# A change to a kernel

A Trainium2 kernel in raw Bass. Each change is traced through the code before it is run; then its result is given, and at the end why.

## The inputs

From the reference program:

~~~python
kernel_name = 'mk_adj_preln_d2_adj_r2_5f3689'
~~~

The reference program's inputs, by name, type and shape:

~~~text
x: float32 [4096, 128]
adj: float32 [4096, 4096]
L0_gnn_weight: float32 [128, 128]
L0_gnn_bias: float32 [128]
L1_gnn_context: float32 [4096, 256]
L1_gnn_W_common: float32 [128, 256]
L1_gnn_w_left: float32 [128]
L1_gnn_b_left: float32 []
L1_gnn_w_right: float32 [128]
L1_gnn_b_right: float32 []
~~~

## The kernel

This version passes the check below. Parts that the changes do not touch are left out, as marked.

~~~python
import math
from contextlib import ExitStack
import concourse.bass as bass
from concourse import mybir
F32 = mybir.dt.float32
F16 = mybir.dt.float16
BF16 = mybir.dt.bfloat16
I8 = mybir.dt.int8
ALU = mybir.AluOpType
ACT = mybir.ActivationFunctionType
AX_X = mybir.AxisListType.X
RMAX = bass.bass_isa.ReduceOp.max
P = 128
Q = 32
NQ = P // Q
L = 4
CH = L * P
XSLOTS = 4
HB = 2
# ... lines 20 to 22 left out
BESIDE = 8
LOW, HIGH = range(NQ // 2), range(NQ // 2, NQ)
MIN_NORM2 = 1e-30
MAX_NORM = 1.0 - 1e-5
ARTANH_RIM = 6.103033822758835
ARTANH_CLIP = 1.0 - 1e-7
LN_EPS = 1e-5
SLOPE = 0.2
SCALE = 4096.0
class Steps:
    def __init__(self, eng, sem, base=0):
        self.eng, self.sem, self.base, self.n = eng, sem, base, 0
    def __call__(self, ins):
        self.n += 1
        ins.then_inc(self.sem, 1)
        self.eng.wait_ge(self.sem, self.base + self.n)
def bass_two_graph_layers(nc, x, adj, weight, bias, context, w_common, w_left, b_left, w_right, b_right, out):
    N, D = x.shape
    C = context.shape[1]
    NK = N // P
    NC = N // CH
# ... lines 44 to 46 left out
    with ExitStack() as ctx:
        def sb(name, shape, dt):
            return ctx.enter_context(nc.sbuf_tensor(name, shape, dt))
        def sem(name):
            return ctx.enter_context(nc.semaphore(name))
        mask = sb("mask", [P, NC, NK, CH], I8)
        h2_room = sb("h2_room", [P, NK * D * 4], I8)
        XT_BYTES = NK * D * 4
        phase_1_bytes = XT_BYTES + XSLOTS * CH * L * 4 + TSLOTS * CH * 4
        phase_2_bytes = 2 * NK * GW * 2 + 3 * 2 * L * CH * 2
        room = sb("room", [P, max(phase_1_bytes, phase_2_bytes) + CH * 4], I8)
        relu_u = sb("relu_u", [P, L, D], F32)
        xk = sb("xk", [P, L, D], F32)
        ident = sb("ident", [P, P], F32)
        r_col = sb("r_col", [P, NK], F32)
        factors = sb("factors", [P, 4, NK], F32)
        a_col, b_col, s1_col, s0_col = (factors[:, n, :] for n in range(4))
        post = sb("post", [P, 64], F32)
# ... lines 65 to 71 stand in the diff
            n = 1
            for s in shape:
                n *= s
            v = tensor[:, offset:offset + n * size].bitcast(dt)
            if len(shape) == 2:
                v = v.rearrange("p (a b) -> p a b", a=shape[0])
            if len(shape) == 3:
                v = v.rearrange("p (a b c) -> p a b c", a=shape[0], b=shape[1])
            return v
        o = 0
        xt = view(room, o, [NK, D], F32)
        o += NK * D * 4
        loaded = view(room, o, [XSLOTS, L * NQ, L * Q], F32)
        o += XSLOTS * CH * L * 4
        turned = view(room, o, [TSLOTS, CH], F32)
        o = room.shape[1] - CH * 4
        support_T = view(room, o, [CH], F32)
# ... lines 89 to 93 left out
        G = [None, None]
# ... lines 95 to 101 left out
        summed = view(h2_room, o, [L, GW], F32)
        o += L * GW * 4
        neg_part = view(h2_room, o, [2, GW], F32)
        o += 2 * GW * 4
        y = view(h2_room, o, [L, D], F32)
        o += L * D * 4
        x1k = view(h2_room, o, [L, D], F32)
        nl = [nl_even, relu_u[:].rearrange("p l d -> p (l d)")]
        scratch = mask[:, :, :, :].rearrange("p c k i -> p (c k i)")
        place = [NC * NK * CH]
        for n, slots in enumerate((pos, neg, pos, neg)):
            slots.append(view(scratch, n * L * CH * 2, [L, CH], BF16))
        def tmp(shape):
            n = 4
            for d in shape:
                n *= d
# ... lines 118 to 132 stand in the diff
        ps_hT = [ps[:, 0, :], ps[:, 1, :]]
# ... lines 134 to 139 stand in the diff
        adj_in = [sem(f"adj_loaded_{s}") for s in range(XSLOTS)]
        block_turned, block_multiplied, half_signed = sem("block_turned"), sem("block_multiplied"), sem("half_signed")
        dve_step, pool_step, weight_heads, weights_summed = (sem("dve_step"), sem("pool_step"), sem("weight_heads"),
# ... lines 143 to 148 left out
        hT_turned, hT_copied, h_squared = sem("hT_turned"), sem("hT_copied"), sem("h_squared")
        mx_done, mx_squared, mx_copied = sem("mx_done"), sem("mx_squared"), sem("mx_copied")
        roots_asked, roots_done = sem("roots_asked"), sem("roots_done")
# ... lines 152 to 166 stand in the diff
        edges_ready, signs_ready, compared, coded = (sem("edges_ready"), sem("signs_ready"), sem("compared"),
                                                     sem("coded"))
        parts_ready, parts_used = sem("parts_ready"), sem("parts_used")
# ... lines 170 to 173 left out
        def nodes(t):
            return t.rearrange("(s b l q) d -> s b q l d", b=NQ, l=L, q=Q)
        x_n, out_n = nodes(x), nodes(out)
        x_l, cx_l = (t.rearrange("(s b l q) d -> l b q s d", b=NQ, l=L, q=Q) for t in (x, context))
        adj_n = adj.rearrange("(s r p) (g b j) -> s g b p r j", r=CH // Q, p=Q, b=NQ, j=L * Q)
        def pick(view_, c):
            if isinstance(c, int):
# ... lines 181 to 184 left out
        def chunked(eng, chunk):
            chunk(0, 0)
            chunk(1, 1)
            with eng.Fori(1, NC // 2) as pair:
                chunk(pair * 2, 0)
                chunk(pair * 2 + 1, 1)
# ... lines 191 to 200 left out
        def by_l(t, l, j=None):
            v = t.rearrange("p (s l) d -> p l s d", l=L)[:, l]
            return v if j is None else v[:, j * L:(j + 1) * L]
# ... lines 204 to 212 left out
        def _(sp):
            def load_nodes(t, src, into, blocks):
                for l in range(L):
                    for b in blocks:
                        sp.dma_start(by_l(t, l)[b * Q:(b + 1) * Q], src[l, b]).then_inc(into[l], 16)
            load_nodes(x_in, x_l, x_in_sem, LOW)
            def store_x1(p):
                sp.wait_ge(x1_ready, p + 1)
                os = pick(out_n, p)
                for b in range(NQ):
                    sp.dma_start(os[b], xk[b * Q:(b + 1) * Q]).then_inc(x1_stored, 16)
            def load_x(p):
                if not (isinstance(p, int) and p == 0):
                    sp.wait_ge(x1_stored, p * (16 * NQ))
                    sp.wait_ge(h2_ready, p)
                xs = pick(x_n, p)
                for b in range(NQ):
                    sp.dma_start(xk[b * Q:(b + 1) * Q], xs[b]).then_inc(xk_loaded, 16)
            def load(c, _):
                rows = pick(adj_n, c)
# ... lines 233 to 246 stand in the diff
                                          nl_dram[bass.ds(c * L, L)]).rearrange("(a l) p -> a (l p)", a=1)
                             .broadcast_to([P, CH])).then_inc(nl_loaded[parity], 16)
            chunked(sp, load)
            sp.wait_ge(nl_stored, 16)
            sp.wait_ge(block_turned, NC * NK - (XSLOTS - 1) * L)
# ... lines 252 to 254 left out
            def rows_out(p):
                os = pick(out_n, p)
                for b in range(NQ):
                    sp.dma_start(x1k[b * Q:(b + 1) * Q], os[b]).then_inc(x1_loaded, 16)
                sp.wait_ge(y_ready, p + 1)
                for b in range(NQ):
                    sp.dma_start(os[b], y[b * Q:(b + 1) * Q]).then_inc(out_stored, 16)
# ... lines 262 to 267 left out
            sp.wait_ge(x1_stored, NC * 16 * NQ)
            sp.wait_ge(rest_ready, NK)
            sp.wait_ge(rest0_ready, NC)
            with sp.Fori(1, NC // 2) as pair:
# ... lines 272 to 274 left out
            for b in range(NQ):
                sp.dma_start(x1k[b * Q:(b + 1) * Q], out_n[NC - 1, b]).then_inc(x1_loaded, 16)
            for l in range(0, L, 2):
                sp.wait_ge(y_ready, NC + l // 2)
                for b in range(NQ):
                    sp.dma_start(out_n[NC - 1, b][:, l:l + 2], y[b * Q:(b + 1) * Q, l:l + 2]).then_inc(out_stored, 16)
# ... lines 281 to 287 stand in the diff
            nc.gpsimd.memset(powers[:, L:2 * L], 0.5).then_inc(powers_made, 1)
            nc.gpsimd.memset(ident[:], 0.0).then_inc(zeroed, 1)
            pool.wait_ge(zeroed, 1)
            nc.gpsimd.affine_select(out=ident[:], in_=ident[:], compare_op=ALU.not_equal, fill=1.0, base=0,
                                    pattern=[[-1, P]], channel_multiplier=1).then_inc(ident_made, 1)
            pool.dma_start(Wc, w_common).then_inc(context_weights_in, 16)
            for n, w in enumerate((w_left, w_right)):
                pool.dma_start(wlr[:, n:n + 1], w.rearrange("(d a) -> d a", a=1)).then_inc(context_weights_in, 16)
            for n, w in enumerate((b_left, b_right)):
                pool.dma_start(wlr[:, 2 + n:3 + n], w.broadcast_to([P, 1])).then_inc(context_weights_in, 16)
            pool.wait_ge(powers_made, 1)
            inv_root, root = (powers[:, n:n + 1] for n in (0, L))
            def power(dst, src, exponent):
                n = src.shape[1]
                return nc.gpsimd.tensor_tensor(dst, src, exponent.broadcast_to([P, n]), ALU.pow)
            def square_h(u):
                l, j, ks = groups[u]
                pool.wait_ge(h_ready, L * (u + 1))
                nc.gpsimd.tensor_tensor(by_l(x_in, l, j), by_l(h, l, j), by_l(h, l, j), ALU.mult).then_inc(h_squared, 1)
            for l in range(L):
                pool.wait_ge(var0_ready, l + 1)
                power(cols_l(sv[:, 2, :], l), cols_l(sv[:, 0, :], l), inv_root).then_inc(rstd0_ready, 1)
                if l == 0:
                    pool.wait_ge(bias_summed, 1)
                    power(post[:, 1:2], post[:, 0:1], root)
                    power(post[:, 3:4], post[:, 0:1], inv_root).then_inc(bias_powers, 1)
                if 0 < l < L - 1:
                    square_h(l - 1)
            for u in range(NG + 1):
                if L - 2 <= u < NG:
                    square_h(u)
                if u >= 2 and u % 2 == 0:
                    l, j, ks = groups[u - 2]
                    pool.wait_ge(mx_copied, u - 1)
                    pool.wait_ge(h_squared, u - 1)
                    got = by_l(mx, l, j)[:, :, 0:D]
                    nc.gpsimd.tensor_tensor(by_l(h, l, j), got, got, ALU.mult).then_inc(mx_squared, 1)
# ... lines 325 to 400 stand in the diff
                scaled, head, rest = h2[:, place_of, :], G[0][:, ks, 0:D], G[0][:, ks, D:2 * D]
                pool.wait_ge(h2_ready, g + 1)
                if g:
                    pool.wait_ge(rest_ready, g * L)
                weight_0 = s0_col[:, ks].unsqueeze(2).broadcast_to([P, L, D])
                nc.gpsimd.tensor_tensor(scaled, h2[:, ks, :], weight_0, ALU.mult).then_inc(rest0_scaled, 1)
                nc.gpsimd.tensor_tensor(head, h2[:, ks, :], weight_0, ALU.mult).then_inc(head0_ready, 1)
                pool.wait_ge(rest0_scaled, g + 1)
# ... lines 409 to 417 stand in the diff
                if not (isinstance(c, int) and c == 0):
                    pool.wait_ge(out_stored, c * (16 * NQ))
                step(nc.gpsimd.tensor_tensor(y, summed[:, :, 0:D], summed[:, :, D:2 * D], ALU.add))
                ins = nc.gpsimd.tensor_tensor(y, y, post[:, 52:52 + L].unsqueeze(2).broadcast_to([P, L, D]), ALU.mult)
                ins.then_inc(summed_read, 1)
                pool.wait_ge(y_relu, c + 1)
                pool.wait_ge(x1_loaded, c * (16 * NQ) + 16 * NQ)
                nc.gpsimd.tensor_tensor(y, y, x1k, ALU.add).then_inc(y_ready, 1)
            last_steps(0, 0)
            last_steps(1, 1)
            with pool.Fori(1, NC // 2 - 1) as pair:
# ... lines 429 to 432 left out
        def _(pe):
# ... lines 434 to 469 left out
            def product(c, parity):
                number = isinstance(c, int)
# ... lines 472 to 483 left out
            def attend(c, parity):
                number = isinstance(c, int)
                for g in range(NC):
                    pe.wait_ge(parts_ready, c * NC + g + 1)
                    for t in range(L):
                        if g == 0 and not (number and c == 0):
                            pe.wait_ge(rows_taken, c * L + t - L + 1)
                        if g == 0 and number and c == 0:
                            if t == 0:
                                pe.wait_ge(weight_cols, 1)
                            if t == 2:
                                pe.wait_ge(sums_ready, NC)
                        for kk in range(L):
                            k = g * L + kk
                            if number and c == 0 and t == 0:
                                pe.wait_ge(rest_ready, k + 1)
                                pe.wait_ge(rest0_ready, g + 1)
                            for w, part in ((0, neg), (1, pos)):
                                mm = pe.matmul(ps[:, 2 * t + w, 0:GW], part[slot(c, g)][:, kk, t * P:(t + 1) * P],
                                               G[w][:, k, :], start=(k == 0), stop=(k == NK - 1))
                        if g == NC - 1:
                            mm.then_inc(rows_summed, 1)
                        elif t == L - 1:
                            mm.then_inc(parts_used, 1)
# ... lines 508 to 524 stand in the diff
                    act.wait_ge(mx_done, u - 1)
                nc.scalar.activation(hT[:, u % 2, :], ps_hT[u % 2], ACT.Copy).then_inc(hT_copied, 1)
            def copy_mx(u):
                l, j, ks = groups[u]
                act.wait_ge(mx_done, u + 1)
                nc.scalar.activation(by_l(mx, l, j).rearrange("p (n a) d -> p n a d", a=2), ps_mx[u % 2],
                                     ACT.Copy).then_inc(mx_copied, 1)
            for u, (l, j, ks) in enumerate(groups):
                act.wait_ge(affine_ready, l + 1)
                for k in ks:
                    nc.scalar.activation(h[:, k, :], x_in[:, k, :], ACT.Relu, bias=sv[:, 3, k:k + 1],
                                         scale=sv[:, 2, k:k + 1]).then_inc(h_ready, 1)
                if u == 0:
                    act.wait_ge(bias_powers, 1)
                    nc.scalar.activation(post[:, 2:3], post[:, 1:2], ACT.Tanh).then_inc(bias_tanh, 1)
# ... lines 540 to 550 left out
            for n, (asked, count, fn, row, rows, done) in enumerate((
# ... lines 552 to 557 left out
                if n == 0:
                    act.wait_ge(v_made, 1)
                    nc.scalar.activation(v_rows.rearrange("p a b -> p (a b)"), ps_v, ACT.Copy).then_inc(v_copied, 1)
# ... lines 561 to 568 left out
            def post_steps(p):
                row = p * L
                def copy():
                    act.wait_ge(block_multiplied, p * NK + NK)
                    if not (isinstance(p, int) and p == 0):
                        act.wait_ge(support_turned, p)
                    nc.scalar.activation(support_T[:], acc_of[0], ACT.Copy).then_inc(support_copied, 1)
                def squares():
                    act.wait_ge(relu_ready, p + 1)
                    nc.scalar.activation(sq1, support, ACT.Square).then_inc(u_squared, 1)
                    nc.scalar.activation(sq2, relu_u[:], ACT.Square).then_inc(relu_squared, 1)
                def tanh():
                    act.wait_ge(shrunk_ready, p + 1)
                    nc.scalar.activation(post[:, 28:32], post[:, 24:28], ACT.Tanh).then_inc(tanh_ready, 1)
                def normed():
                    act.wait_ge(norm2_ready, p + 1)
                    if isinstance(p, int) and p == NC - 1:
                        act.wait_ge(rest0_ready, 1)
                    for l in range(L):
                        dst = (h2[:, row + l, :] if isinstance(p, int) else
                               h2[:, bass.ds(row + l, 1), :].rearrange("p o d -> p (o d)"))
# ... lines 590 to 601 stand in the diff
                for half in range(TH):
                    act.wait_ge(block_turned, c * NK + HB * (half + 1))
                    slots = half % HALVES * HB
                    nc.scalar.activation(mc[:, half * HB:(half + 1) * HB, :], turned[:, slots:slots + HB, :],
                                         ACT.Sign).then_inc(half_signed, 1)
                    if number and c == 0:
                        for k in range(XT_AHEAD + half * HB, min(NK, XT_AHEAD + (half + 1) * HB)):
                            bias_part(k)
                    if half in steps:
                        steps[half]()
                    if half % HALVES == HALVES - 1:
                        tile = half // HALVES + XSLOTS
                        if tile < NC:
# ... lines 615 to 625 stand in the diff
                for k in range(g * L, g * L + L):
                    nc.scalar.activation(G[1][:, k, 0:D], h2[:, k, :], ACT.Copy,
                                         scale=s1_col[:, k:k + 1]).then_inc(head_ready, 1)
            def edges(c, parity):
                number = isinstance(c, int)
                mc = mask[:, c] if number else mask[:, bass.ds(c, 1)].rearrange("p o k i -> p (o k) i")
                for g in range(NC):
                    if number and c == 0 and g:
                        heads(g)
                    if number and c == 0:
                        if g >= 3:
                            act.wait_ge(parts_used, g - 2)
                    elif number and c == 1 and g < 2:
                        act.wait_ge(edges_ready, NC)
                    elif g == 3:
# ... lines 641 to 646 left out
                    if g == (1 if number else 2) and not (number and c == 0):
# ... lines 648 to 650 left out
                    ins = None
                    for kk in range(compared_by_dve(c, g), L):
                        k = g * L + kk
                        ins = nc.scalar.activation(pos[slot(c, g)][:, kk, :], nl[parity], ACT.Sign, scale=-1.0,
                                                   bias=r_col[:, k:k + 1])
                    if ins is not None:
# ... lines 657 to 665 stand in the diff
                act.wait_ge(summed_read, p + 1)
                nc.scalar.activation(y, y, ACT.Relu).then_inc(y_relu, 1)
            def scale_rows(p):
                for t in range(L):
                    act.wait_ge(rows_summed, p * L + t + 1)
                    if not (isinstance(p, int) and p == 0 and t < 2):
                        act.wait_ge(rows_taken, p * L + t - 1)
                    nc.scalar.activation(neg_part[:, t % 2, :], ps[:, 2 * t, 0:GW], ACT.Copy,
                                         scale=cols(b_col, p * L + t, 1)).then_inc(neg_scaled, 1)
            chunked(act, edges)
            scale_rows(NC - 1)
        @block.vector
        def _(dve):
            v = nc.vector
            step = Steps(dve, dve_step)
# ... lines 681 to 685 left out
            for l in range(L):
                dve.wait_ge(x_in_sem[l], 16 * NQ)
                ks = range(l, NK, L)
                for k in ks:
                    ins = v.bn_stats(stats0[:, k, :], x_in[:, k, :])
# ... lines 691 to 693 left out
                for k in ks:
                    ins = v.bn_aggr(mv0[:, k, :], stats0[:, k, :])
                step(ins)
                v.tensor_scalar(cols_l(sv[:, 0, :], l), by_l(mv0, l)[:, :, 1], LN_EPS, None, ALU.add).then_inc(
                    var0_ready, 1)
                if l == 1:
# ... lines 700 to 702 left out
                    v.tensor_scalar(hb_colv, b_colv, post[:, 4:5], None, ALU.mult).then_inc(bias_ready, 1)
                if l == 0:
# ... lines 705 to 707 left out
                    v.tensor_scalar(post[:, 0:1], post[:, 0:1], MIN_NORM2, None, ALU.max).then_inc(bias_summed, 1)
# ... lines 709 to 713 left out
            def turn_block(c, k):
                g, l = k // L, k % L
                if l == 0:
                    dve.wait_ge(adj_in[g % XSLOTS], c * (16 * NQ * NC // XSLOTS) + 16 * NQ * (g // XSLOTS + 1))
# ... lines 718 to 721 left out
                v.transpose(
                    turned[:, k % TSLOTS, :].rearrange("p (l b i) -> p b l i", l=L, b=NQ),
                    loaded[:, g % XSLOTS, :, l * Q:(l + 1) * Q].rearrange("p (b l) q -> p b l q", b=NQ)).then_inc(
                    block_turned, 1)
            for u in range(NG + 2):
                if u < NG:
                    l, j, ks = groups[u]
# ... lines 729 to 732 left out
                if u >= 2:
                    l, j, ks = groups[u - 2]
# ... lines 735 to 741 left out
                    ins = v.reduce_sum(cols_l(sv[:, 6, :], l, j), by_l(h, l, j), AX_X)
# ... lines 743 to 745 left out
            def artanh_over(n, inv, dst, cap, asked):
# ... lines 747 to 750 left out
                v.tensor_scalar(hi, p, -1.0, 1.0, ALU.mult, ALU.add).then_inc(act_asked, 1)
# ... lines 752 to 763 left out
            v.tensor_scalar(sv[:, 5:7, :], sv[:, 5:7, :], MIN_NORM2, None, ALU.max).then_inc(roots_asked, 1)
# ... lines 765 to 788 left out
            step(v.scalar_tensor_tensor(out=T1, in0=T2, scalar=2.0, in1=T1, op0=ALU.mult, op1=ALU.add))
            step(v.tensor_tensor(T2, B, B, ALU.mult))
            step(v.scalar_tensor_tensor(out=HN, in0=T2, scalar=b2, in1=T1, op0=ALU.mult, op1=ALU.add))
            v.tensor_scalar(HN, HN, MIN_NORM2, None, ALU.max).then_inc(roots_asked, 1)
            dve.wait_ge(roots_done, 2)
            step(v.reciprocal(sv[:, 24, :], HN))
            artanh_over(HN, sv[:, 24, :], T1, MAX_NORM, 3)
            v.tensor_tensor(T2, B, T1, ALU.mult)
            v.tensor_tensor(T1, A, T1, ALU.mult).then_inc(tangent_scales, 1)
            dve.wait_ge(tangent_scales, 1)
            def tangent(k):
# ... lines 800 to 813 stand in the diff
                    v.reduce_sum(post[:, 0:4], sq1, AX_X)
                def sums_relu():
# ... lines 816 to 838 stand in the diff
                    for l in ls:
                        ins = v.bn_stats(stats[:, l, :], xk[:, l, :])
                    if ls[-1] == L - 1:
                        chain(ins)
                def variance():
                    v.memset(post[:, 61:62], 0.0)
                    for l in range(L):
# ... lines 846 to 860 stand in the diff
                for k in range(NK):
                    if not (number and c == 0 and k < TSLOTS):
                        turn_block(c, k)
                    if number and c == 0:
# ... lines 865 to 871 stand in the diff
                    dve.wait_ge(block_multiplied, (NC - 1) * NK + NK // 2)
                    dve.wait_ge(nl_loaded[0], 16)
                else:
                    dve.wait_ge(edges_ready, c * NC + g + 1)
                for kk in range(compared_by_dve(c, g)):
                    k = g * L + kk
                    ins = v.tensor_scalar(pos[slot(c, g)][:, kk, :], nl[parity], r_col[:, k:k + 1], -1.0,
                                          ALU.is_le, ALU.add)
                ins.then_inc(compared, 1)
# ... lines 881 to 883 left out
            dve.wait_ge(factors_ready, 1)
            for w, s_col in ((0, s0_col), (1, s1_col)):
                ins = v.tensor_copy(G[w][:, :, 2 * D], s_col[:])
            ins.then_inc(weight_heads, 1)
            dve.wait_ge(weight_heads, 1)
            for w, s_col in ((0, s0_col), (1, s1_col)):
                ins = v.tensor_tensor(G[w][:, :, 2 * D + 1], s_col[:], G[w][:, :, 2 * D], ALU.subtract)
            ins.then_inc(weight_cols, 1)
            last.pop(0)()
            def rests(g, part):
                first = g * L + part * HB if g else 0
                for k in range(first, g * L + (part + 1) * HB) if g or part else ():
                    dve.wait_ge(head_ready, k + 1)
                    v.scalar_tensor_tensor(out=G[1][:, k, D:2 * D], in0=h2[:, k, :], scalar=s1_col[:, k:k + 1],
                                           in1=G[1][:, k, 0:D], op0=ALU.mult, op1=ALU.subtract).then_inc(
                        rest_ready, 1)
            def split(c, parity):
                number = isinstance(c, int)
# ... lines 902 to 906 left out
                for g in range(NC):
# ... lines 908 to 916 left out
                    v.tensor_tensor(pos_g, pos_g, neg_g, ALU.add).then_inc(coded, 1)
                    if not ahead:
                        rests(g, 1)
                    rows_at = 0 if number and c == 1 else 1
                    if ahead and g + 1 < NC and not rows_at <= g <= 1:
                        compare(c, parity, g + 1)
                    dve.wait_ge(coded, c * NC + g + 1)
# ... lines 924 to 930 stand in the diff
                    if ahead and g <= 1 and g >= rows_at:
                        compare(c, parity, g + 1)
            def take(p, t):
                if t == 0 and not (isinstance(p, int) and p == 0):
                    dve.wait_ge(summed_read, p)
                dve.wait_ge(neg_scaled, p * L + t + 1)
                v.scalar_tensor_tensor(out=summed[:, t, :], in0=ps[:, 2 * t + 1, 0:GW],
                                       scalar=cols(a_col, p * L + t, 1), in1=neg_part[:, t % 2, :],
                                       op0=ALU.mult, op1=ALU.add).then_inc(rows_taken, 1)
            def take_rows(p):
# ... lines 941 to 943 left out
                v.tensor_tensor(post[:, 56:60], summed[:, :, 2 * D], summed[:, :, 2 * D + 1], ALU.add).then_inc(
                    weights_summed, 1)
                dve.wait_ge(weights_summed, p + 1)
                v.reciprocal(post[:, 52:56], post[:, 56:60]).then_inc(recip_ready, 1)
            chunked(dve, split)
            final = Steps(dve, final_step)
            for l in range(0, L, 2):
                take(NC - 1, l)
                take(NC - 1, l + 1)
                if l == 0:
                    dve.wait_ge(out_stored, (NC - 1) * (16 * NQ))
                two = slice(l, l + 2)
# ... lines 956 to 959 left out
                for n in (l, l + 1):
                    ins = v.tensor_scalar(y[:, n], y[:, n], post[:, 52 + n:53 + n], 0.0, ALU.mult, ALU.max)
                final(ins)
                dve.wait_ge(x1_loaded, NC * (16 * NQ))
                v.tensor_tensor(y[:, two], y[:, two], x1k[:, two], ALU.add).then_inc(y_ready, 1)
# ... lines 965 to 967 left out
def kernel(**inputs):
# ... lines 969 to 973 left out
    arrays, args = {}, []
    for name in _INS:
# ... lines 976 to 979 left out
        args.append(nc.dram_tensor(f"in_{name}_dram", a.shape, _mybir.dt.from_np(a.dtype), kind="ExternalInput").ap())
    for i, (shape, dtype) in enumerate(_OUTS):
        dt = _mybir.dt.from_np(_np.dtype(dtype))
        args.append(nc.dram_tensor(f"out_{i}_dram", shape, dt, kind="ExternalOutput").ap())
# ... lines 984 to 986 left out
~~~

## The check

Each version is built for the chip and then run in the instruction-level simulator with its race detector on. The run must end, and the outputs must be finite and agree with the reference within bounds. A version can fail by a data race, a semaphore race, a deadlock, NaN or inf, wrong values, a read of memory that it has not written, or a refusal by the build. The simulator fills memory that was never written with NaN and refuses most reads of bytes that still belong to an earlier tile.

## Change 1, to the kernel above

~~~diff
--- before.py
+++ after.py
@@ -65,7 +65,6 @@
         stats = sb("stats", [P, L, 6], F32)
         mv = sb("mv", [P, L, 2], F32)
         powers = sb("powers", [P, 2 * L], F32)
-        euler = sb("euler", [P, 1], F32)
         constants = sb("constants", [P, 3], F32)
         def view(tensor, offset, shape, dt):
             size = {F32: 4, F16: 2, BF16: 2}[dt]
@@ -118,15 +117,27 @@
             place[0] -= n
             assert place[0] >= NK * CH
             return view(scratch, place[0], shape, F32)
-        cx, v_rows, w_wide, lr, extreme = tmp([NK, C]), tmp([2, C]), tmp([2, P]), tmp([2, NK]), tmp([NK])
-        neg_l, wlr, Wc = tmp([NK]), tmp([4]), tmp([C])
+        cx = tmp([NK, C])
+        w_wide, Wc = tmp([2, P]), tmp([C])
         x_in, h, mx = tmp([NK, D]), tmp([NK, D]), tmp([NK, D + 1])
         W_in, WT, b_colv, hb_colv = tmp([D]), tmp([D + 1]), tmp([1]), tmp([1])
         bias_b, hb, b_sq = tmp([D]), tmp([D]), tmp([D])
         hT, fb = tmp([2, L * P]), tmp([XT_AHEAD, D])
         stats0, mv0 = tmp([NK, 6]), tmp([NK, 2])
         sv, table_cells = tmp([26, NK]), tmp([5])
-        products = x_in.rearrange("p k d -> p (k d)")[:, 0:BESIDE * C].rearrange("p (k c) -> p k c", c=C)
+        def products_in(t):
+            return t.rearrange("p k d -> p (k d)")[:, 0:BESIDE * C].rearrange("p (k c) -> p k c", c=C)
+        last_part = NK // BESIDE - 1
+        first_products, products = products_in(x_in), products_in(cx[:, last_part * BESIDE:, :])
+        spare_at = (NC - 2) * L * D * 4
+        def late(shape):
+            nonlocal spare_at
+            at = spare_at
+            spare_at += math.prod(shape) * 4
+            assert spare_at <= NK * D * 4
+            return view(h2_room, at, shape, F32)
+        v_rows, lr, extreme, neg_l = late([2, C]), late([2, NK]), late([2]), late([NK])
+        wlr, top_row = late([4]), late([P])
         ps = ctx.enter_context(nc.psum_tensor("ps", [P, 8, 512], F32))
         acc = [ps[:, 0, :], ps[:, 1, :]]
         support, sq1, sq2 = (ps[:, n, :].rearrange("p (l d) -> p l d", l=L) for n in (5, 6, 7))
@@ -134,6 +145,7 @@
         ps_mx = [ps[:, n:n + 2, 0:2 * (D + 1)].rearrange("p n (a d) -> p n a d", a=2) for n in (2, 6)]
         ps_v, ps_W = ps[:, 4, :], ps[:, 5, 0:P + 1]
         nl_dram = nc.dram_tensor("neg_left", (NK, P), F32, kind="Internal").ap()
+        top_dram = nc.dram_tensor("top_right", (P, 1), F32, kind="Internal").ap()
         weights_in, context_weights_in = sem("weights_in"), sem("context_weights_in")
         x_in_sem, cx_in = [sem(f"x_loaded_{l}") for l in range(L)], [sem(f"context_loaded_{l}") for l in range(L)]
         zeroed, ident_made, powers_made = sem("ident_zeroed"), sem("ident_made"), sem("powers_made")
@@ -152,15 +164,17 @@
         act_asked, act_done = sem("act_asked"), sem("act_done")
         tangent_scales, fb_ready, xt_ready = sem("tangent_scales"), sem("fb_ready"), sem("xt_ready")
         v_made, v_copied = sem("v_made"), sem("v_copied")
-        beside_step, rmax_all, nl_stored, factors_ready = (sem("beside_step"), sem("rmax_all"), sem("nl_stored"),
-                                                           sem("factors_ready"))
+        beside_step, nl_stored, factors_ready = sem("beside_step"), sem("nl_stored"), sem("factors_ready")
+        r_ready, top_ready = sem("r_ready"), sem("top_ready")
+        top_stored, top_loaded = sem("top_stored"), sem("top_loaded")
+        exponents_ready, exponentials_done = sem("exponents_ready"), sem("exponentials_done")
+        post_step = sem("post_step")
         support_copied, support_turned = sem("support_copied"), sem("support_turned")
         relu_ready, u_squared, relu_squared = sem("relu_ready"), sem("u_squared"), sem("relu_squared")
         sums_ready, norms_ready = sem("sums_ready"), sem("norms_ready")
         shrunk_ready, tanh_ready = sem("shrunk_ready"), sem("tanh_ready")
         xk_loaded, x1_ready, x1_stored = sem("xk_loaded"), sem("x1_ready"), sem("x1_stored")
-        var_ready, std_ready, norm2_ready, h2_ready = (sem("var_ready"), sem("std_ready"), sem("norm2_ready"),
-                                                       sem("h2_ready"))
+        var_ready, norm2_ready, h2_ready = sem("var_ready"), sem("norm2_ready"), sem("h2_ready")
         nl_loaded = [sem("nl_loaded_even"), sem("nl_loaded_odd")]
         weight_cols = sem("weight_cols")
         head_ready, rest_ready, rest0_ready = sem("head_ready"), sem("rest_ready"), sem("rest0_ready")
@@ -233,14 +247,15 @@
                 for g in range(NC):
                     if not (isinstance(c, int) and c == 0 and g < XSLOTS):
                         sp.wait_ge(block_turned, c * NK + L * (g - XSLOTS + 1))
-                    for b in LOW:
+                    first_tiles = isinstance(c, int) and c == 0 and g < XSLOTS
+                    for b in (0, 2, 1, 3) if first_tiles else LOW:
                         sp.dma_start(loaded[b * Q:(b + 1) * Q, g % XSLOTS], rows[g, b]).then_inc(
                             adj_in[g % XSLOTS], 16)
                     if isinstance(c, int) and c == 0 and g == XSLOTS - 1:
                         load_nodes(cx, cx_l, cx_in, range(NQ))
-                    if g == 1 and not (isinstance(c, int) and c < 2):
+                    if g == 4 and not (isinstance(c, int) and c < 2):
                         store_x1(c - 2)
-                    if g == 3 and not (isinstance(c, int) and c < 1):
+                    if g == 6 and not (isinstance(c, int) and c < 1):
                         load_x(c - 1)
             def neg_left_row(c, parity):
                 sp.dma_start(nl[parity], (nl_dram[c * L:(c + 1) * L] if isinstance(c, int) else
@@ -281,7 +296,6 @@
             sp.wait_ge(out_stored, (NC + 1) * 16 * NQ)
         @block.gpsimd
         def _(pool):
-            nc.gpsimd.memset(euler[:], math.e)
             for n, value in enumerate((SLOPE, SCALE, 0.0)):
                 nc.gpsimd.memset(constants[:, n:n + 1], value)
             nc.gpsimd.memset(powers[:, 0:L], -0.5)
@@ -325,76 +339,100 @@
             pool.wait_ge(context_weights_in, 16 * 5)
             nc.gpsimd.tensor_copy(w_wide, wlr[:, 0:2].unsqueeze(2).broadcast_to([P, 2, P])).then_inc(w_widened, 1)
             side, tt = Steps(pool, beside_step), nc.gpsimd.tensor_tensor
-            def left_or_right(w, part):
+            def product_of(w, part):
                 ks = slice(part * BESIDE, (part + 1) * BESIDE)
-                if w == 0 and part == 0:
-                    pool.wait_ge(v_copied, 1)
-                    pool.wait_ge(roots_asked, 1)
-                    for l in range(L):
-                        pool.wait_ge(cx_in[l], 16 * NQ)
-                side(nc.gpsimd.tensor_tensor(products, cx[:, ks, :],
-                                             v_rows[:, w, :].unsqueeze(1).broadcast_to([P, BESIDE, C]), ALU.mult))
+                room_of = first_products if part == last_part else products
+                side(tt(room_of, cx[:, ks, :], v_rows[:, w, :].unsqueeze(1).broadcast_to([P, BESIDE, C]), ALU.mult))
+            def sum_of(w, part):
+                ks = slice(part * BESIDE, (part + 1) * BESIDE)
+                room_of = first_products if part == last_part else products
                 n = C // 2
                 while n:
-                    dst = products[:, :, 0:n] if n > 1 else lr[:, w, ks].unsqueeze(2)
-                    side(nc.gpsimd.tensor_tensor(dst, products[:, :, 0:n], products[:, :, n:2 * n], ALU.add))
+                    dst = room_of[:, :, 0:n] if n > 1 else lr[:, w, ks].unsqueeze(2)
+                    side(tt(dst, room_of[:, :, 0:n], room_of[:, :, n:2 * n], ALU.add))
                     n //= 2
             def sums_and_rows():
-                side(tt(r_col[:], lr[:, 1, :], wlr[:, 3:4].broadcast_to([P, NK]), ALU.add))
+                tt(r_col[:], lr[:, 1, :], wlr[:, 3:4].broadcast_to([P, NK]), ALU.add).then_inc(r_ready, 1)
                 side(tt(lr[:, 0, :], lr[:, 0, :], wlr[:, 2:3].broadcast_to([P, NK]), ALU.add))
                 side(tt(neg_l, constants[:, 2:3].broadcast_to([P, NK]), lr[:, 0, :], ALU.subtract))
                 pool.dma_start(nl_dram.rearrange("k p -> p k"), neg_l, allow_slow_non_contiguous=True).then_inc(
                     nl_stored, 16)
-            def largest():
-                for k in range(1, NK):
-                    so_far = r_col[:, 0:1] if k == 1 else extreme[:, k % 2:k % 2 + 1]
-                    side(nc.gpsimd.tensor_scalar(extreme[:, 1 - k % 2:2 - k % 2], r_col[:, k:k + 1], so_far, None,
-                                                 ALU.max))
-                nc.gpsimd.partition_all_reduce(extreme[:, 2:3], extreme[:, NK % 2:NK % 2 + 1], P, RMAX).then_inc(
-                    rmax_all, 1)
-                pool.wait_ge(rmax_all, 1)
+            def store_largest():
+                pool.wait_ge(top_ready, 1)
+                pool.dma_start(top_dram, extreme[:, 0:1]).then_inc(top_stored, 16)
+            def everyones_largest():
+                pool.wait_ge(top_stored, 16)
+                pool.dma_start(top_row, top_dram.rearrange("p a -> a p").broadcast_to([P, P])).then_inc(top_loaded, 16)
             def exponents():
-                R = extreme[:, 2:3].broadcast_to([P, NK])
+                pool.wait_ge(top_ready, 2)
+                R = extreme[:, 1:2].broadcast_to([P, NK])
                 pool.wait_ge(nl_stored, 16)
                 side(tt(a_col, lr[:, 0, :], R, ALU.add))
                 side(tt(s1_col, r_col[:], R, ALU.subtract))
                 side(tt(b_col, a_col, constants[:, 0:1].broadcast_to([P, NK]), ALU.mult))
                 side(tt(s0_col, s1_col, constants[:, 0:1].broadcast_to([P, NK]), ALU.mult))
                 nc.gpsimd.tensor_scalar(lr[:, 0, :], a_col, 0.0, None, ALU.max)
-                side(nc.gpsimd.tensor_scalar(extreme, a_col, 0.0, SLOPE, ALU.min, ALU.mult))
-                side(tt(lr[:, 0, :], lr[:, 0, :], extreme, ALU.add))
-                side(tt(a_col, a_col, lr[:, 0, :], ALU.subtract))
-                side(tt(b_col, b_col, lr[:, 0, :], ALU.subtract))
-            def exponentials(n):
-                two = factors[:, 2 * n:2 * n + 2, :].rearrange("p a k -> p (a k)")
-                side(nc.gpsimd.tensor_tensor(two, euler[:].broadcast_to([P, 2 * NK]), two, ALU.pow))
-                if n == 1:
-                    nc.gpsimd.tensor_tensor(two, two, constants[:, 1:2].broadcast_to([P, 2 * NK]), ALU.mult).then_inc(
-                        factors_ready, 1)
-            parts = [(left_or_right, (w, part)) for w in range(2) for part in range(NK // BESIDE)]
-            parts += [(sums_and_rows, ()), (largest, ()), (exponents, ()), (exponentials, (0,)),
-                      (exponentials, (1,))]
-            def beside(n=1):
-                for _ in range(n):
-                    if parts:
-                        f, args = parts.pop(0)
-                        f(*args)
+                side(nc.gpsimd.tensor_scalar(neg_l, a_col, 0.0, SLOPE, ALU.min, ALU.mult))
+                side(tt(lr[:, 0, :], lr[:, 0, :], neg_l, ALU.add))
+                tt(a_col, a_col, lr[:, 0, :], ALU.subtract).then_inc(exponents_ready, 1)
+                tt(b_col, b_col, lr[:, 0, :], ALU.subtract).then_inc(exponents_ready, 1)
+            def scaled_weights():
+                pool.wait_ge(exponentials_done, 1)
+                two = factors[:, 2:4, :].rearrange("p a k -> p (a k)")
+                tt(two, two, constants[:, 1:2].broadcast_to([P, 2 * NK]), ALU.mult).then_inc(factors_ready, 1)
+            part_order = [last_part] + list(range(last_part))
+            turns = [(w, part) for part in part_order for w in range(2)]
+            def beside(n):
+                w, part = turns[n // 2] if n < 2 * len(turns) else (None, None)
+                if part is not None:
+                    product_of(w, part) if n % 2 == 0 else sum_of(w, part)
+                elif n == 2 * len(turns):
+                    sums_and_rows()
+                elif n == 2 * len(turns) + 1:
+                    store_largest()
+                elif n == 2 * len(turns) + 2:
+                    everyones_largest()
+                elif n == 2 * len(turns) + 3:
+                    exponents()
+            def shrink(p):
+                UI, RN, F, VN = (post[:, a:a + L] for a in (8, 12, 20, 24))
+                pool.wait_ge(sums_ready, p + 1)
+                chain = Steps(pool, post_step, p * POOL_POST)
+                chain(tt(post[:, 8:16], post[:, 0:8], powers[:], ALU.pow))
+                chain(nc.gpsimd.tensor_scalar(F, UI, ARTANH_RIM, 1.0, ALU.mult, ALU.min))
+                tt(VN, F, RN, ALU.mult).then_inc(shrunk_ready, 1)
+                chain(tt(post[:, 16:20], post[:, 4:8], powers[:, 0:L], ALU.pow))
+            def residual(p):
+                INV, TH_, TF, CO = (post[:, a:a + L] for a in (16, 28, 32, 56))
+                pool.wait_ge(tanh_ready, p + 1)
+                chain = Steps(pool, post_step, p * POOL_POST + 3)
+                chain(nc.gpsimd.tensor_scalar(TF, TH_, MAX_NORM, None, ALU.min))
+                chain(tt(CO, TF, INV, ALU.mult))
+                chain(tt(relu_u[:], relu_u[:], CO.unsqueeze(2).broadcast_to([P, L, D]), ALU.mult))
+                pool.wait_ge(xk_loaded, p * (16 * NQ) + 16 * NQ)
+                tt(xk[:], relu_u[:], xk[:], ALU.add).then_inc(x1_ready, 1)
+            def affine(p):
+                pool.wait_ge(var_ready, p + 1)
+                chain = Steps(pool, post_step, p * POOL_POST + 6)
+                nc.gpsimd.tensor_scalar(post[:, 44:48], mv[:, :, 0], -1.0, None, ALU.mult)
+                chain(tt(post[:, 48:52], post[:, 40:44], powers[:, 0:L], ALU.pow))
+                tt(post[:, 36:40], post[:, 44:48], post[:, 48:52], ALU.mult).then_inc(norm2_ready, 1)
+            POOL_POST = 7
+            pool.wait_ge(v_copied, 1)
+            for l in range(L):
+                pool.wait_ge(cx_in[l], 16 * NQ)
             pool.wait_ge(xt_ready, NK)
-            beside()
-            def norms(p):
-                pool.wait_ge(sums_ready, p + 1)
-                nc.gpsimd.tensor_tensor(post[:, 8:16], post[:, 0:8], powers[:], ALU.pow).then_inc(norms_ready, 1)
-            def inverse_std(p):
-                pool.wait_ge(var_ready, p + 1)
-                nc.gpsimd.tensor_tensor(post[:, 48:52], post[:, 40:44], powers[:, 0:L], ALU.pow).then_inc(std_ready, 1)
-            for p in range(5):
-                norms(p)
-                beside(2)
-                inverse_std(p)
-                beside()
-            with pool.Fori(5, NC - 1) as p:
-                norms(p)
-                inverse_std(p)
+            beside(0)
+            beside(1)
+            for p in range(NC - 1):
+                shrink(p)
+                beside(3 * p + 2)
+                if p == NC - 2:
+                    scaled_weights()
+                residual(p)
+                beside(3 * p + 3)
+                affine(p)
+                beside(3 * p + 4)
             pool.wait_ge(weight_cols, 1)
             for g in range(NC):
                 ks, place_of = (slice(n * L, n * L + L) for n in (g, (g - 1) % NC))
@@ -409,9 +447,11 @@
                 pool.wait_ge(head0_ready, g + 1)
                 nc.gpsimd.tensor_tensor(rest, scaled, head, ALU.subtract).then_inc(rest0_ready, 1)
                 if g == 1:
-                    norms(NC - 1)
+                    shrink(NC - 1)
+                if g == 2:
+                    residual(NC - 1)
                 if g == 4:
-                    inverse_std(NC - 1)
+                    affine(NC - 1)
             def last_steps(c, parity):
                 step = Steps(pool, pool_step, c)
                 pool.wait_ge(recip_ready, c + 1)
@@ -508,17 +548,18 @@
             chunked(pe, attend)
         @block.scalar
         def _(act):
+            def load_x_high(l):
+                for b in HIGH:
+                    act.dma_start(by_l(x_in, l)[b * Q:(b + 1) * Q], x_l[l, b]).then_inc(x_in_sem[l], 16)
+            load_x_high(0)
             act.dma_start(W_in, weight).then_inc(weights_in, 16)
             act.dma_start(b_colv, bias.rearrange("(d a) -> d a", a=1)).then_inc(weights_in, 16)
             act.dma_start(bias_b, bias.rearrange("(a d) -> a d", a=1).broadcast_to([P, D])).then_inc(weights_in, 16)
             def load_high(rows, g):
                 for b in HIGH:
                     act.dma_start(loaded[b * Q:(b + 1) * Q, g % XSLOTS], rows[g, b]).then_inc(adj_in[g % XSLOTS], 16)
-            for l in range(L):
-                for b in HIGH:
-                    act.dma_start(by_l(x_in, l)[b * Q:(b + 1) * Q], x_l[l, b]).then_inc(x_in_sem[l], 16)
-            for g in range(XSLOTS):
-                load_high(adj_n[0], g)
+            for l in range(1, L):
+                load_x_high(l)
             def copy_hT(u):
                 act.wait_ge(hT_turned, u + 1)
                 if u >= 2:
@@ -590,12 +631,19 @@
                         ins = nc.scalar.activation(dst, xk[:, l, :], ACT.Relu, bias=post[:, 36 + l:37 + l],
                                                    scale=post[:, 48 + l:49 + l])
                     ins.then_inc(h2_ready, 1)
-                return {0: copy, 4: squares, 8: tanh, 15: normed}
+                return copy, squares, tanh, normed
             acc_of = [None]
             def signs(c, parity):
                 number = isinstance(c, int)
                 acc_of[0] = acc[1 - parity]
-                steps = {} if number and c == 0 else post_steps(c - 1)
+                steps = {}
+                if c >= 1:
+                    copy, squares, tanh, _ = post_steps(c - 1)
+                    steps = {0: copy, 4: squares, 9: tanh}
+                if c >= 2:
+                    steps[2] = post_steps(c - 2)[3]
+                if c == NC - 1:
+                    steps[7] = exponentials
                 mc = mask[:, c] if number else mask[:, bass.ds(c, 1)].rearrange("p o k i -> p (o k) i")
                 rows = pick(adj_n, c)
                 further = None if number and c == NC - 1 else adj_n[c + 1] if number else pick(adj_n, c + 1)
@@ -615,11 +663,16 @@
                             load_high(rows, tile)
                         elif further is not None:
                             load_high(further, tile - NC)
+            def exponentials():
+                act.wait_ge(exponents_ready, 2)
+                every = factors[:].rearrange("p a k -> p (a k)")
+                nc.scalar.activation(every, every, ACT.Exp).then_inc(exponentials_done, 1)
             for c in range(NC):
                 signs(c, c % 2)
             acc_of[0] = acc[1]
-            last = post_steps(NC - 1)
-            last[0]()
+            last_copy, last_squares, last_tanh, last_normed = post_steps(NC - 1)
+            last_copy()
+            post_steps(NC - 2)[3]()
             act.wait_ge(half_signed, NC * TH)
             def heads(g):
                 act.wait_ge(h2_ready, g + 1)
@@ -657,9 +710,11 @@
                         ins.then_inc(signs_ready, 1)
                     if number and c == 0 and g == 0:
                         heads(g)
-                        last[4]()
-                    if number and c == 0 and g in (2, 6):
-                        last[8 if g == 2 else 15]()
+                        last_squares()
+                    if number and c == 0 and g == 2:
+                        last_tanh()
+                    if number and c == 0 and g == 6:
+                        last_normed()
                     if g == NC // 2 and not (number and c == 0):
                         relu_rows(c - 1)
             def relu_rows(p):
@@ -800,14 +855,14 @@
                 dve.wait_ge(fb_ready, k + 1)
                 v.scalar_tensor_tensor(out=xt[:, k, :], in0=mx[:, k, 0:D], scalar=T1[:, k:k + 1],
                                        in1=fb[:, k % XT_AHEAD, :], op0=ALU.mult, op1=ALU.add).then_inc(xt_ready, 1)
-            POST = 6
+            POST = 3
             def post_steps(p):
                 first = isinstance(p, int) and p == 0
                 chain = Steps(dve, dve_step, p * POST + step.n)
-                UI, RN, INV, F, VN, TH_, TF, CO = (post[:, a:b] for a, b in (
-                    (8, 12), (12, 16), (16, 20), (20, 24), (24, 28), (28, 32), (32, 36), (56, 60)))
                 def relu():
                     dve.wait_ge(support_turned, p + 1)
+                    if not first:
+                        dve.wait_ge(x1_ready, p)
                     v.tensor_scalar(relu_u[:], support, 0.0, None, ALU.max).then_inc(relu_ready, 1)
                 def sums_u():
                     dve.wait_ge(u_squared, p + 1)
@@ -816,23 +871,6 @@
                     dve.wait_ge(relu_squared, p + 1)
                     chain(v.reduce_sum(post[:, 4:8], sq2, AX_X))
                     v.tensor_scalar(post[:, 0:8], post[:, 0:8], MIN_NORM2, None, ALU.max).then_inc(sums_ready, 1)
-                def shrink():
-                    dve.wait_ge(norms_ready, p + 1)
-                    chain(v.tensor_scalar(F, UI, ARTANH_RIM, 1.0, ALU.mult, ALU.min))
-                    v.tensor_tensor(VN, F, RN, ALU.mult).then_inc(shrunk_ready, 1)
-                def coefficient():
-                    dve.wait_ge(tanh_ready, p + 1)
-                    v.reciprocal(INV, VN)
-                    chain(v.scalar_tensor_tensor(out=TF, in0=TH_, scalar=MAX_NORM, in1=F, op0=ALU.min, op1=ALU.mult))
-                    chain(v.tensor_tensor(CO, TF, INV, ALU.mult))
-                def residual(ls):
-                    if ls[0] == 0:
-                        dve.wait_ge(xk_loaded, p * (16 * NQ) + 16 * NQ)
-                    for l in ls:
-                        ins = v.scalar_tensor_tensor(out=xk[:, l, :], in0=relu_u[:, l, :], scalar=CO[:, l:l + 1],
-                                                     in1=xk[:, l, :], op0=ALU.mult, op1=ALU.add)
-                    if ls[-1] == L - 1:
-                        ins.then_inc(x1_ready, 1)
                 def spread(ls):
                     if ls[0] == 0:
                         dve.wait_ge(x1_ready, p + 1)
@@ -846,15 +884,8 @@
                         ins = v.bn_aggr(mv[:, l, :], stats[:, l, :])
                     chain(ins)
                     v.tensor_scalar(post[:, 40:44], mv[:, :, 1], LN_EPS, None, ALU.add).then_inc(var_ready, 1)
-                def affine():
-                    dve.wait_ge(std_ready, p + 1)
-                    if not first:
-                        dve.wait_ge(h2_ready, p)
-                    v.scalar_tensor_tensor(out=post[:, 36:40], in0=mv[:, :, 0], scalar=-1.0, in1=post[:, 48:52],
-                                           op0=ALU.mult, op1=ALU.mult).then_inc(norm2_ready, 1)
-                return {7: relu, 12: sums_u, 13: sums_relu, 17: shrink, 20: coefficient,
-                        21: lambda: residual((0, 1)), 22: lambda: residual((2, 3)), 23: lambda: spread((0, 1)),
-                        24: lambda: spread((2, 3)), 25: variance, 29: affine}
+                return {7: relu, 12: sums_u, 13: sums_relu, 28: lambda: spread((0, 1)), 29: lambda: spread((2, 3)),
+                        30: variance}
             def turn(c, parity):
                 number = isinstance(c, int)
                 steps = {} if number and c == 0 else post_steps(c - 1)
@@ -865,7 +896,14 @@
                         tangent(k)
                     if k in steps:
                         steps[k]()
-            chunked(dve, turn)
+                    if c == NC - 2 and k == 15:
+                        dve.wait_ge(r_ready, 1)
+                        v.reduce_max(extreme[:, 0:1], r_col[:], AX_X).then_inc(top_ready, 1)
+                    if c == NC - 1 and k == 3:
+                        dve.wait_ge(top_loaded, 16)
+                        v.reduce_max(extreme[:, 1:2], top_row, AX_X).then_inc(top_ready, 1)
+            for c in range(NC):
+                turn(c, c % 2)
             last = [f for _, f in sorted(post_steps(NC - 1).items())]
             def compare(c, parity, g):
                 if isinstance(c, int) and c == 0 and g == 0:
@@ -924,7 +962,7 @@
                     v.tensor_scalar(neg_g, pos_g, 3.0, None, ALU.is_equal)
                     v.tensor_scalar(pos_g, pos_g, 4.0, None, ALU.is_ge).then_inc(parts_ready, 1)
                     if not ahead:
-                        for _ in range({0: 2, 1: 1, 2: 3, 3: 3, 4: 1}.get(g, 0)):
+                        for _ in range({0: 2, 3: 3}.get(g, 0)):
                             last.pop(0)()
                     if g == rows_at and ahead:
                         take_rows(c - 1)
~~~

### Trace

1. Hunks in order.
 - `euler` goes.
 - The scratch split changes: `cx`, `w_wide`, `Wc` stay in the mask scratch; `v_rows, lr, extreme, neg_l, wlr` move to `late(...)` in `h2_room`, where `top_row` is new; `products` becomes `cx`'s last part, `first_products` is in `x_in`.
 - New `top_dram`; new semaphores `r_ready`, `top_*`, `exponents_ready`, `exponentials_done`, `post_step`; `rmax_all`, `std_ready` go.
 - SP loads all four blocks of the first tiles; `store_x1` moves to g 4, `load_x` to g 6.
 - Pool gains `shrink`, `residual`, `affine` and a DRAM-based maximum.
 - ACT drops the first `load_high`s, moves `normed` a chunk later, and gains `exponentials`.
 - DVE drops shrink, coefficient, residual and affine, sets `POST = 3`, unrolls `turn`, gains two `reduce_max`, and changes the pops of `last`.

2. Sizes. `ps[:, n, :]` holds 512 columns split as L by D, so D = 128. The steps at g 6 and k 30 fit NC = 8, NK = 32, the size used below. `spare_at` = 6·4·128·4 = 12288 of 16384 bytes, leaving 4096. `lr` 256, `extreme` 8, `neg_l` 128, `wlr` 16, `top_row` 512, `v_rows` 8C: it fits for any C up to 128, and an assert guards it.

3. Does the late area clash with h2? It covers rows 24 to 31. Rows 24–27 are written by `post_steps(NC - 2)[3]()`, after ACT's signs loop. In `signs(7)` ACT already waited `exponents_ready` 2, whose second increment is Pool's last read of `lr`. `neg_l`'s DMA is covered by `nl_stored`, `extreme`'s by `top_stored`, and DVE's read of `top_row` by `top_ready` 2. Rows 28–31 are first written by Pool itself at g = 0, later still. Closed.

4. Products. `part_order` = 3, 0, 1, 2. Part 3 multiplies into `x_in` for both w (n = 0..3), then parts 0..2 use `cx[:, 24:]`, already consumed. Pool waits `v_copied`, all `cx_in` and `xt_ready` NK first; the last follows DVE's reductions over `x_in`. The final use of `cx` is n = 15, at p = 4. ACT's `signs(6)` runs normed(4) after `norm2_ready` 5, after that Pool work, so `signs(7)` overwriting the top of mask is ordered. `x_in` is done in p = 0, before signs reaches its chunks. `lr` receives all 4 parts for both w before n = 16 reads it.

5. The maximum. n = 16 is p = 4 (3·4+4); n = 17, 18, 19 are p = 5. DVE at c = 6, k = 15 waits `r_ready` 1, given at p = 4. Pool p = 5: `shrink` needs sums from k = 13, then `top_ready` 1 from k = 15, then `residual(5)`, then the broadcast DMA after `top_stored` 16, then `affine(5)`, then `exponents` waiting `top_ready` 2. DVE gives that at c = 7, k = 3 after `top_loaded` 16. Does DVE need anything behind Pool's wait to get there? k = 28 of c = 6 needs `x1_ready` 6, from `residual(5)`, before the wait. ACT half 2 of `signs(7)` needs `norm2_ready` 6, from `affine(5)`, also before it. No cycle. `top_row` is a [P, P] view filled whole by a [1, P] row broadcast to P partitions.

6. Exponentials. ACT at half 7 of `signs(7)` waits `exponents_ready` 2; half 7 needs 16 turned blocks, which DVE gives by k = 15, passing only relu and sums. Pool waits `exponentials_done` between `shrink(6)` and `residual(6)`; ACT's tanh is at half 9, after. No cycle. The factor order a, b, s1, s0 makes one `Exp` over all four equal to the old powers, and `factors[:, 2:4]` is scaled as before. ACT's `heads` later reads the scaled `s1_col`: normed(6) waits `norm2_ready` 7, from `affine(6)`, behind `scaled_weights` in Pool's FIFO. Closed.

7. `post_step` counts: shrink gives 3 (powers, F, INV), residual 3 with base +3, affine 1 with base +6; 7 = `POOL_POST`. The unstepped write of `post[:, 44:48]` precedes the waited pow, so Pool's wait on the pow's increment covers it too. The algebra holds: old min(tanh)·F/(F·RN) equals new min(tanh)·RN^-1, with `powers[:, 0:L]` = -0.5. DVE's count: `sums_relu`, `spread`, `variance` = 3 = `POST`.

8. Can `relu_u` be overwritten early? Pool rewrites it in place after `tanh_ready`, which follows ACT's Square reading it. DVE's next relu has `if not first: dve.wait_ge(x1_ready, p)`, after Pool's final read. Closed by that line. Pool touches no PSUM here.

9. Can `affine(p)` overwrite `post[:, 36:40]` while normed(p-1), now a chunk late, still reads it? `affine(p)` waits `var_ready` p+1, behind `x1_ready` p+1, behind `xk_loaded`, behind `load_x(p)`, which has `sp.wait_ge(h2_ready, p)`: normed(p-1) is done. It holds for p = 1, 6 and, if the omitted SP tail calls `load_x(7)`, for 7. `xk` rests on the same chain; `mv` and `post[:, 0:8]` are rewritten only after a later `x1_ready`.

10. SP progress in chunk c: at g = 4 `store_x1(c-2)` needs residual(c-2), from chunk c-1. At g = 6 `load_x(c-1)` needs `h2_ready` c-1, ACT's half 2. DVE's k = 28 needs `xk_loaded` from that same load, whose waits are met by about 12 turned blocks. No cycle. The first tiles still bring 4·16 = 64 increments per slot, now all from SP; ACT's later reload waits `block_turned`.

11. Tail. `last` has six entries: one pop before split, two at g 0, three at g 3. Pool: `shrink(7)` at g 1 after sums at g 0; `residual(7)` at g 2 after ACT's tanh at g 2; DVE's spread at g 3; `affine(7)` at g 4; ACT normed at g 6. Pool's g = 4 needs `rest_ready` 16, given by `rests(3, 1)` ahead of the pops. PE's wait on `sums_ready` NC is met at g 0. It runs through.

12. Removed names: `std_ready`, `rmax_all` and `euler` have no printed use left; `norms_ready` is still created but nothing printed waits on it. The omitted PE and SP lines are not shown.

13. Weighing: no fault survived. The riskiest access is the late area under h2 rows 24–27, closed by `act.wait_ge(exponents_ready, 2)` ahead of `post_steps(NC - 2)[3]()`; next is Pool's in-place `relu_u`, closed by `dve.wait_ge(x1_ready, p)`. The forecast is that the version passes; doubt stays with the omitted lines.

Verdict before the run: it passes the check (chance of passing: 82 in 100).

### Result

The version passed the check. It also gave the right result on a Trainium2 chip.

## Why change 1 passed

A near version failed with a data race:

~~~text
RaceCondition: Single-core race (core 0)
READ(factors) without proper synchronization with prior op WRITE(factors) which is Pool instruction #189, but this READ is only synchronized with Pool instructions through #188.
Prior Instruction I-932 :  PL TensorTensor out=[dt.float32@factors_set+32:[[128, 128], [1, 32]]] in=[dt.float32@factors_set+32:[[128, 128], [1, 32]], dt.float32@h2_room_set+3584:[[4096, 128], [1, 32]]] op=AluOpType.subtract  update:S[exponents_ready]++1
[cut]
~~~

From that version to this one:

~~~diff
--- before.py
+++ after.py
@@ -665,5 +665,5 @@
                             load_high(further, tile - NC)
             def exponentials():
-                act.wait_ge(exponents_ready, 1)
+                act.wait_ge(exponents_ready, 2)
                 every = factors[:].rearrange("p a k -> p (a k)")
                 nc.scalar.activation(every, every, ACT.Exp).then_inc(exponentials_done, 1)
~~~

A place that the run shows can break is the hand-over of the exponents from Pool to ACT. Pool's `exponents()` ends with two subtracts, into `a_col` and into `b_col`, and each carries `.then_inc(exponents_ready, 1)`. ACT then rewrites all of `factors` in place with one `Exp`, so it must see both done. The line that keeps it right is `act.wait_ge(exponents_ready, 2)`.

The near version had `act.wait_ge(exponents_ready, 1)`. Its message names a read of `factors` ordered only through Pool instruction #188, while #189 is the writer. That writer is I-932, a subtract whose output is `factors_set+32` with 32 columns, which is `b_col`, and which itself updates `exponents_ready`. A count of 1 is met by the `a_col` subtract alone. The printed part does not name the reader, but the only line that differs is the wait just before the `Exp` over `every`, which reads `b_col`, so the reader is that `Exp`.

The rule comes from the code and the message: where nothing else orders the read, a wait must count the last producer's increment. The Trainium skill's GPSIMD page agrees, since completion gates only what waits on that instruction's semaphore. The same count also orders Pool's last read of `lr` before `post_steps(NC - 2)[3]()` writes `h2` rows over the late area, an order that the wait on `norm2_ready` in `normed` gives as well, since `affine(6)` comes after `exponents()` in Pool's queue.

The trace in hindsight. The forecast was right. Step 3 came closest to the deciding line, by noting that the second `exponents_ready` increment is Pool's last read of `lr`; step 6 checked that same wait for a cycle but did not say that it orders the `b_col` write before `Exp`. Recounts hold: 12288 of 16384 bytes, `post_step` 3 + 3 + 1 = 7, `POST` 3, six entries in `last` popped 1, 2 and 3, 4·16 = 64 per slot. No conclusion is found false, but three reasons are too narrow. Step 6 has DVE pass only relu and sums by k = 15, yet it also waits `top_loaded` 16 at k = 3, a wait that step 5 had cleared. Step 2 vouches only for C up to 128, while the message puts `lr` at `h2_room_set+3584`, 512 elements past 3072, so C is 256; `v_rows` then takes 2048 bytes and the area uses 2968 of its 4096. With that C, `cx` fills two chunks of mask, so step 4 should also have ordered `signs(6)`: it overwrites parts 0 and 1, last read at n = 10, and ACT had already waited for `affine(3)` in `signs(5)`. Step 9 for p = 7 leaned on an omitted SP tail, and step 12 left PE and SP lines open; the pass settles both for the simulator, and the reported right result on a chip is a separate run.

To carry over. When two instructions of one engine each increment a semaphore and another engine then reads both outputs in a single instruction, check that its wait counts both increments.
